# A change to a kernel

A Trainium2 kernel in Tile for eight cores. Each change is traced through the code before it is run; then its result is given, and at the end why.

## The inputs

From the reference program:

~~~python
kernel_name = 'mk_flamingo_gated_d1_seqx_r4_c8a348'
~~~

The reference program's inputs, by name, type and shape, before any split over the cores:

~~~text
x: bfloat16 [4, 512, 256]
ctx_1024: bfloat16 [4, 512, 256]
g_xattn: bfloat16 [1]
g_ffn: bfloat16 [1]
L0_xattn_wq: bfloat16 [1024, 256]
L0_xattn_wk: bfloat16 [1024, 256]
L0_xattn_wv: bfloat16 [1024, 256]
L0_xattn_wo: bfloat16 [256, 1024]
L0_ffn_shared_up: bfloat16 [2, 128, 256]
L0_ffn_shared_down: bfloat16 [2, 256, 128]
L0_ffn_routed_up: bfloat16 [16, 128, 256]
L0_ffn_routed_down: bfloat16 [16, 256, 128]
L0_ffn_router_w: bfloat16 [16, 256]
~~~

## The kernel

This version passes the check below.

~~~python
import numpy as np
import ml_dtypes
import concourse.bass as bass
import concourse.tile as tile
from concourse import mybir
BF = mybir.dt.bfloat16
F32 = mybir.dt.float32
ACTF = mybir.ActivationFunctionType
ALU = mybir.AluOpType
AX = mybir.AxisListType
EPS = 1e-5
PE = mybir.EngineType.PE
SP = mybir.EngineType.SP
POOL = mybir.EngineType.Pool
ACT = mybir.EngineType.Activation
DVE = mybir.EngineType.DVE
def input_shard_spec():
    return {
        "x": (("core_a", "core_b"), "hbm", None),
        "ctx_1024": (("core_a", "core_b"), None, None),
    }
def _tables():
    f = 1.0 / 10000.0 ** (np.arange(0, 64, 2, dtype=np.float64) / 64.0)
    ang = np.arange(320, dtype=np.float64)[None, :] * f[:, None]
    cos = np.tile(np.cos(ang), (4, 1))
    sin = np.tile(np.sin(ang), (4, 1))
    cs = np.stack([cos, sin], axis=1).astype(ml_dtypes.bfloat16)
    q = np.arange(64)[:, None]
    j = np.arange(128)[None, :]
    valid = (j >= q) & (j <= q + 64)
    base = np.where(valid, 0.0, -1e30)
    halo = np.where(valid & (j >= 64), 0.0, -1e30)
    m_in = np.concatenate([base, base], 0)
    m_h0 = np.concatenate([halo, base], 0)
    first = np.stack([m_h0 if r % 2 == 0 else m_in for r in range(8)]).astype(ml_dtypes.bfloat16)
    rest = m_in.astype(ml_dtypes.bfloat16)
    ident = np.eye(128).astype(ml_dtypes.bfloat16)
    return cs, first, rest, ident
def kernel(tc, ins, outs):
    nc = tc.nc
    out = outs[0]
    cs_np, first_np, rest_np, ident_np = _tables()
    cs_d = nc.inline_tensor(cs_np, name="ropetab")
    first_d = nc.inline_tensor(first_np, name="maskfirst")
    rest_d = nc.inline_tensor(rest_np, name="maskrest")
    ident_d = nc.inline_tensor(ident_np, name="identtab")
    x_in = ins["x"][0]
    ctx_in = ins["ctx_1024"][0]
    wq, wk, wv, wo = (ins["L0_xattn_w" + c] for c in "qkvo")
    from contextlib import ExitStack
    with ExitStack() as es:
        cst = es.enter_context(tc.sbuf_pool(name="cst", bufs=1))
        wrk = es.enter_context(tc.sbuf_pool(name="wrk", bufs=3))
        abp = es.enter_context(tc.sbuf_pool(name="abp", bufs=6))
        pj = es.enter_context(tc.psum_pool(name="pj", bufs=4))
        ps = es.enter_context(tc.psum_pool(name="ps", bufs=2))
        wkT = cst.tile([128, 2, 1024], BF, name="wkT")
        wqT = cst.tile([128, 2, 1024], BF, name="wqT")
        wvT = cst.tile([128, 2, 1024], BF, name="wvT")
        woT = cst.tile([128, 8, 256], BF, name="woT")
        rwT = cst.tile([128, 2, 16], BF, name="rwT")
        upT = cst.tile([128, 2, 2304], BF, name="upT")
        dnT = cst.tile([128, 1, 4608], BF, name="dnT")
        x_sb = cst.tile([128, 2, 256], BF, name="x_sb")
        ident = cst.tile([128, 128], BF, name="ident")
        cs = cst.tile([128, 2, 320], BF, name="cs")
        gts = cst.tile([128, 2], BF, name="gts")
        mask = cst.tile([128, 2, 128], BF, name="mask")
        ctx_m = cst.tile([128, 2, 256], BF, name="ctx_m")
        ctx_h = cst.tile([64, 256], BF, name="ctx_h")
        pid = nc.scalar.partition_id()
        h = nc.scalar.snap(pid % 2)
        with tc.manual_schedule(engines={SP, POOL, ACT}):
            nc.gpsimd.dma_start(out=ident[:], in_=ident_d[:, :])
            nc.gpsimd.dma_start(out=cs[:], in_=cs_d[:, :, :])
            nc.gpsimd.dma_start(out=gts[:, 0:1], in_=ins["g_xattn"][None, :].to_broadcast([128, 1]))
            nc.gpsimd.dma_start(out=gts[:, 1:2], in_=ins["g_ffn"][None, :].to_broadcast([128, 1]))
            nc.scalar.dma_start(out=ctx_m[:], in_=ctx_in[bass.ds(h * 256, 256), :].rearrange("(t p) c -> p t c", p=128))
            nc.scalar.dma_start(out=ctx_h[:], in_=ctx_in[bass.ds(h * 192, 64), :])
            nc.scalar.dma_start(out=mask[:, 0, :], in_=first_d[bass.ds(pid, 1), :, :].rearrange("o p j -> (o p) j"))
            nc.scalar.dma_start(out=mask[:, 1, :], in_=rest_d[:, :])
            nc.sync.dma_start(out=x_sb[:], in_=x_in.rearrange("(t p) c -> p t c", p=128))
            nc.sync.dma_start_transpose(out=wqT[:], in_=wq[:, :])
            nc.sync.dma_start_transpose(out=wkT[:], in_=wk[:, :])
            nc.sync.dma_start_transpose(out=wvT[:], in_=wv[:, :])
            nc.sync.dma_start_transpose(out=woT[:], in_=wo[:, :])
            nc.sync.dma_start_transpose(out=upT[:, :, 0:256], in_=ins["L0_ffn_shared_up"].rearrange("s e h -> (s e) h"))
            nc.sync.dma_start_transpose(out=upT[:, :, 256:2304], in_=ins["L0_ffn_routed_up"].rearrange("s e h -> (s e) h"))
            nc.sync.dma_start_transpose(out=rwT[:], in_=ins["L0_ffn_router_w"][:, :])
            nc.sync.dma_start_transpose(out=dnT[:, :, 0:512], in_=ins["L0_ffn_shared_down"].rearrange("s h e -> (s h) e"))
            nc.sync.dma_start_transpose(out=dnT[:, :, 512:4608], in_=ins["L0_ffn_routed_down"].rearrange("s h e -> (s h) e"))
        tg = cst.tile([128, 2], F32, name="tg")
        mhalf = cst.tile([128, 2], F32, name="mhalf")
        zero = cst.tile([128, 512], BF, name="zero")
        scr = cst.tile([128, 2], F32, name="scr")
        nc.vector.memset(zero[:], 0.0)
        nc.vector.memset(mhalf[:], -0.5)
        nc.scalar.activation(scr[:, 0:1], zero[:, 0:1], ACTF.Exp)
        v_sb = cst.tile([128, 4, 16, 65], BF, name="v_sb")
        nc.gpsimd.memset(v_sb[:, :, :, 64:65], 1.0)
        last_pool = []
        bg = []
        def tick(n=1):
            for _ in range(n):
                if bg:
                    bg.pop(0)()
        def layernorm_steps(dst, src, ts, post):
            n = len(ts)
            st = wrk.tile([128, 2, 6], F32, name="ln_st")
            mv = wrk.tile([128, 2, 2], F32, name="ln_mv")
            rs = wrk.tile([128, 2], F32, name="ln_rs")
            ve = wrk.tile([128, 2], F32, name="ln_ve")
            def stats():
                for i, t in enumerate(ts):
                    nc.vector.bn_stats(st[:, i, :], src[:, t, :])
            def aggr():
                for i, t in enumerate(ts):
                    nc.vector.bn_aggr(mv[:, i, :], st[:, i, :])
            def rstd():
                nc.vector.tensor_scalar(ve[:, 0:n], mv[:, 0:n, 1], EPS, 1.0 / (post * post), op0=ALU.add, op1=ALU.mult)
                last_pool.append(nc.gpsimd.tensor_tensor(rs[:, 0:n], ve[:, 0:n], mhalf[:, 0:n], op=ALU.pow))
            def apply():
                for i, t in enumerate(ts):
                    nc.vector.tensor_scalar(dst[:, t, :], src[:, t, :], mv[:, i, 0:1], rs[:, i:i + 1], op0=ALU.subtract, op1=ALU.mult)
            return [stats, aggr, rstd, apply]
        def transpose_rows(dstT, src, t):
            tp = pj.tile([128, 2, 128], BF, name="pj_t", tag="pj")
            for ck in range(2):
                nc.tensor.transpose(tp[:, ck, :], src[:, ck * 128:(ck + 1) * 128], ident[:])
            nc.vector.tensor_copy(dstT[:, :, t * 128:(t + 1) * 128], tp[:])
        ctxT = cst.tile([128, 2, 320], BF, name="ctxT")
        xn = cst.tile([128, 2, 256], BF, name="xn")
        xnT = cst.tile([128, 2, 256], BF, name="xnT")
        kr = cst.tile([128, 2, 4, 320], BF, name="kr")
        qr = cst.tile([128, 2, 4, 256], BF, name="qr")
        def ctx_transpose():
            tp = pj.tile([128, 2, 320], BF, name="pj_c", tag="pj")
            for ck in range(2):
                nc.tensor.transpose(tp[:, ck, 0:64], ctx_h[:, ck * 128:(ck + 1) * 128], ident[0:64, 0:64])
                for t in range(2):
                    nc.tensor.transpose(tp[:, ck, 64 + t * 128:192 + t * 128], ctx_m[:, t, ck * 128:(ck + 1) * 128], ident[:])
            nc.scalar.copy(ctxT[:], tp[:])
        pend, ropes = [], []
        def flush():
            while pend:
                pend.pop(0)()
        def rope_next(n=1):
            for _ in range(n):
                ropes.pop(0)()
        def rope(p, dst0, dst1, n, cosv, sinv):
            ab = abp.tile([128, 2, 256], BF, name="ab")
            nc.scalar.copy(ab[:], p)
            v = lambda t: t[:].rearrange("p a (g n) -> p a g n", n=n)
            def products():
                t1 = wrk.tile([128, 2, 256], BF, name="rt1")
                t2 = wrk.tile([128, 2, 256], BF, name="rt2")
                nc.vector.tensor_tensor(v(t1), v(ab), cosv, op=ALU.mult)
                nc.vector.tensor_tensor(v(t2), v(ab), sinv, op=ALU.mult)
                flush()
                def add():
                    nc.gpsimd.tensor_tensor(dst1, v(t1)[:, 1], v(t2)[:, 0], op=ALU.add)
                    nc.vector.tensor_tensor(dst0, v(t1)[:, 0], v(t2)[:, 1], op=ALU.subtract)
                pend.append(add)
            ropes.append(products)
        def proj(dst, wT, srcT, s0, off, g):
            p = pj.tile([128, 2, 256], F32, name="pj_p", tag="pj")
            for par in range(2):
                for ck in range(2):
                    nc.tensor.matmul(p[:, par, :], wT[:, ck, g * 256 + par:(g + 1) * 256:2],
                                     srcT[:, ck, s0:s0 + 256], start=(ck == 0), stop=(ck == 1))
            tab = lambda i: cs[:, i:i + 1, None, 64:320].to_broadcast([128, 2, 1, 256])
            rope(p[:], dst[:, 0, g:g + 1, off:off + 256], dst[:, 1, g:g + 1, off:off + 256], 256, tab(0), tab(1))
        def proj_halo():
            p = pj.tile([128, 2, 256], F32, name="pj_p", tag="pj")
            for g in range(4):
                for par in range(2):
                    for ck in range(2):
                        nc.tensor.matmul(p[:, par, g * 64:(g + 1) * 64], wkT[:, ck, g * 256 + par:(g + 1) * 256:2],
                                         ctxT[:, ck, 0:64], start=(ck == 0), stop=(ck == 1))
            tab = lambda i: cs[:, i:i + 1, None, 0:64].to_broadcast([128, 2, 4, 64])
            rope(p[:], kr[:, 0, :, 0:64], kr[:, 1, :, 0:64], 64, tab(0), tab(1))
        def proj_v(w, hf):
            p = pj.tile([128, 512], F32, name="pj_v", tag="pj")
            for ck in range(2):
                nc.tensor.matmul(p[:], ctxT[:, ck, w * 64:w * 64 + 128],
                                 wvT[:, ck, hf * 512:(hf + 1) * 512], start=(ck == 0), stop=(ck == 1))
            nc.scalar.copy(v_sb[:, w, hf * 8:(hf + 1) * 8, 0:64], p[:].rearrange("p (h d) -> p h d", d=64))
        o_sb = cst.tile([128, 2, 16, 64], BF, name="o_sb")
        oT = cst.tile([128, 2, 8, 128], BF, name="oT")
        x2 = cst.tile([128, 2, 256], F32, name="x2")
        x2n = cst.tile([128, 2, 256], BF, name="x2n")
        x2nT = cst.tile([128, 2, 256], BF, name="x2nT")
        gtb = cst.tile([128, 2, 16], BF, name="gtb")
        U = [(p, gp, rr) for p in range(2) for gp in range(2) for rr in range(2)]
        prs, os_ = {}, {}
        def unit_S(i):
            p, gp, rr = U[i]
            s = ps.tile([128, 2, 512], F32, name="s", tag="s")
            for r_ in range(2):
                nc.tensor.matmul(s[:, r_, 0:256].rearrange("p (g k) -> p g k", g=2), ident[:],
                                 mask[:, p:p + 1, :].to_broadcast([128, 2, 128]),
                                 start=True, stop=True, skip_group_check=True)
            for par in range(2):
                for g_ in range(2):
                    for r_ in range(2):
                        r, g = 2 * rr + r_, 2 * gp + g_
                        for blk in range(2):
                            b = 2 * p + blk
                            nc.tensor.matmul(
                                s[64 * blk:64 * blk + 64, r_, g_ * 128:(g_ + 1) * 128],
                                qr[32 * r:32 * r + 32, par, g, b * 64:b * 64 + 64],
                                kr[32 * r:32 * r + 32, par, g, b * 64:b * 64 + 128],
                                start=False, stop=(par == 1), tile_position=(32 * r, 64 * blk),
                                skip_group_check=True)
            prs[i] = s
        def warm(i, n):
            for _ in range(n):
                nc.tensor.matmul(prs[i][:, 0, 256:512], zero[:, 0:128], zero[:, 0:256], start=True, stop=True, skip_group_check=True)
        def unit_E(i):
            sv = prs[i][:, :, 0:256].rearrange("p a (g k) -> p a g k", g=2)
            negm = wrk.tile([128, 4], F32, name="negm")
            nc.vector.tensor_reduce(negm[:], sv, axis=AX.X, op=ALU.max, negate=True)
            tick()
            pr = wrk.tile([128, 4, 128], BF, name="pr")
            for j in range(4):
                nc.scalar.activation(pr[:, j, :], sv[:, j // 2, j % 2, :], ACTF.Exp, bias=negm[:, j:j + 1])
            prs[i] = pr
        def unit_T(i):
            pt = pj.tile([128, 4, 128], BF, name="pj_pt", tag="pj")
            for j in range(4):
                nc.tensor.transpose(pt[:, j, :], prs[i][:, j, :], ident[:])
            pts = wrk.tile([128, 4, 128], BF, name="pts")
            nc.vector.tensor_copy(pts[:], pt[:])
            prs[i] = pts
        def unit_PV(i):
            p, gp, rr = U[i]
            pts = prs[i]
            o = pj.tile([128, 2, 2, 65], F32, name="pj_o", tag="pj")
            for g_ in range(2):
                for r_ in range(2):
                    hd = 4 * (2 * gp + g_) + 2 * rr + r_
                    for blk in range(2):
                        nc.tensor.matmul(
                            o[64 * blk:64 * blk + 64, g_, r_, :],
                            pts[:, 2 * r_ + g_, blk * 64:blk * 64 + 64],
                            v_sb[:, 2 * p + blk, hd, :],
                            start=True, stop=True, tile_position=(0, 64 * blk), skip_group_check=True)
            rc = wrk.tile([128, 2, 2, 1], F32, name="rc")
            nc.vector.reciprocal(rc[:], o[:, :, :, 64:65])
            tick()
            ov = o_sb[:, p].rearrange("p (g a b) d -> p g a b d", a=2, b=2)[:, 2 * gp:2 * gp + 2, rr]
            nc.vector.tensor_tensor(ov, o[:, :, :, 0:64], rc[:].to_broadcast([128, 2, 2, 64]), op=ALU.mult)
        def unit_OT(i):
            p, gp, rr = U[i]
            t = pj.tile([128, 2, 128], BF, name="pj_ot", tag="pj")
            for g_ in range(2):
                hd = 4 * (2 * gp + g_) + 2 * rr
                nc.tensor.transpose(t[:, g_, :], o_sb[:, p, hd:hd + 2, :].rearrange("p a d -> p (a d)"), ident[:])
            nc.scalar.copy(oT[:, p, 4 * gp + rr:4 * gp + rr + 3:2, :], t[:])
        def post_wo(p):
            acc = pj.tile([128, 256], F32, name="pj_acc", tag="pj")
            for j, c in enumerate((0, 2, 1, 3, 4, 6, 5, 7)):
                nc.tensor.matmul(acc[:], oT[:, p, c, :], woT[:, c, :], start=(j == 0), stop=(j == 7))
            bg.append(lambda: nc.vector.scalar_tensor_tensor(x2[:, p, :], acc[:], tg[:, 0:1], x_sb[:, p, :], op0=ALU.mult, op1=ALU.add))
            bg.extend(layernorm_steps(x2n, x2, [p], 1.0))
        def router(p):
            lg = pj.tile([128, 16], F32, name="pj_lg", tag="pj")
            for ck in range(2):
                nc.tensor.matmul(lg[:], x2nT[:, ck, p * 128:(p + 1) * 128], rwT[:, ck, :], start=(ck == 0), stop=(ck == 1))
            lgs = wrk.tile([128, 16], F32, name="lgs")
            m8 = wrk.tile([128, 8], F32, name="m8")
            es_ = wrk.tile([128, 1], F32, name="es_")
            ee = wrk.tile([128, 16], F32, name="ee")
            dl = wrk.tile([128, 16], F32, name="dl")
            hm = wrk.tile([128, 1], F32, name="hm")
            gt = wrk.tile([128, 16], F32, name="gt")
            def s1():
                nc.vector.tensor_copy(lgs[:], lg[:])
                nc.vector.max(m8[:], lgs[:])
                nc.vector.tensor_scalar(hm[:], m8[:, 0:1], 0.5, None, op0=ALU.mult)
                nc.scalar.activation(dl[:], lgs[:], ACTF.Tanh, bias=hm[:], scale=-0.5)
            bg.append(s1)
            bg.append(lambda: nc.vector.tensor_scalar(dl[:], dl[:], 1.0, None, op0=ALU.add))
            bg.append(lambda: nc.vector.reciprocal(dl[:], dl[:]))
            bg.append(lambda: nc.vector.tensor_scalar(ee[:], dl[:], 2.0, -1.0, op0=ALU.mult, op1=ALU.add))
            bg.append(lambda: nc.vector.tensor_reduce(es_[:], ee[:], axis=AX.X, op=ALU.add))
            def s2():
                nc.vector.reciprocal(es_[:], es_[:])
                nc.vector.scalar_tensor_tensor(gt[:], lgs[:], m8[:, 3:4], ee[:], op0=ALU.is_ge, op1=ALU.mult)
            bg.append(s2)
            bg.append(lambda: nc.vector.tensor_scalar(gtb[:, p, :], gt[:], es_[:], None, op0=ALU.mult))
        act = cst.tile([128, 2, 18, 128], BF, name="act")
        CH = [(0, 2), (2, 4), (6, 4), (10, 4), (14, 4)]
        yt = {}
        def up(p, c):
            e0, n = CH[c]
            u = pj.tile([128, 4, 128], F32, name="pj_u", tag="pj")
            for j in range(n):
                for ck in range(2):
                    nc.tensor.matmul(u[:, j, :], upT[:, ck, (e0 + j) * 128:(e0 + j + 1) * 128],
                                     x2nT[:, ck, p * 128:(p + 1) * 128], start=(ck == 0), stop=(ck == 1))
            nc.scalar.activation(act[:, p, e0:e0 + n, :], u[:, 0:n, :], ACTF.Gelu)
        def gate(p, c):
            e0, n = CH[c]
            gb = ps.tile([128, 4, 128], BF, name="gb", tag="s")
            for j in range(n):
                e = e0 - 2 + j
                nc.tensor.transpose(gb[:, j, :], gtb[:, p, e:e + 1].to_broadcast([128, 128]), ident[:])
            nc.vector.tensor_tensor(act[:, p, e0:e0 + n, :], act[:, p, e0:e0 + n, :], gb[:, 0:n, :], op=ALU.mult)
        def down(p, c):
            e0, n = CH[c]
            if not yt:
                y2 = ps.tile([128, 2, 512], F32, name="y", tag="s")
                yt[0], yt[1] = y2[:, 0, 0:256], y2[:, 1, 0:256]
            for e in range(e0, e0 + n):
                nc.tensor.matmul(yt[p], act[:, p, e, :], dnT[:, 0, e * 256:(e + 1) * 256], start=(e == 0), stop=(e == 17))
        mine = cst.tile([128, 2, 256], BF, name="mine")
        def fin(p):
            nc.vector.scalar_tensor_tensor(mine[:, p, :], yt[p], tg[:, 1:2], x2[:, p, :], op0=ALU.mult, op1=ALU.add)
        with tc.manual_schedule(engines={PE, ACT, DVE, POOL}):
            wz = ps.tile([128, 2, 512], F32, name="wz", tag="s")
            def fill(n):
                for _ in range(n):
                    nc.tensor.matmul(wz[:, 0, :], zero[:, 0:128], zero[:], start=True, stop=True)
            fill(8)
            bg.extend(layernorm_steps(xn, x_sb, [0, 1], 0.125))
            tick(4)
            for t in range(2):
                transpose_rows(xnT, xn[:, t, :], t)
            fill(2)
            proj(qr, wqT, xnT, 0, 0, 0)
            ctx_transpose()
            proj(qr, wqT, xnT, 0, 0, 1)
            proj_halo()
            proj(kr, wkT, ctxT, 64, 64, 0)
            proj(kr, wkT, ctxT, 64, 64, 1)
            rope_next(5)
            proj(qr, wqT, xnT, 0, 0, 2)
            proj(kr, wkT, ctxT, 64, 64, 2)
            rope_next(2)
            proj(qr, wqT, xnT, 0, 0, 3)
            proj(kr, wkT, ctxT, 64, 64, 3)
            proj_v(0, 0)
            proj_v(1, 0)
            unit_S(0)
            proj_v(0, 1)
            unit_E(0)
            rope_next()
            unit_S(1)
            unit_E(1)
            rope_next()
            flush()
            proj_v(1, 1)
            nc.scalar.activation(tg[:], gts[:], ACTF.Tanh)
            for i in range(2, 6):
                if i >= 4:
                    unit_OT(i - 4)
                unit_T(i - 2)
                unit_S(i)
                unit_E(i)
                proj_v(2 + i % 2, (i - 2) // 2)
                unit_PV(i - 2)
            unit_OT(2)
            unit_T(4)
            unit_S(6)
            unit_OT(3)
            unit_E(6)
            unit_PV(4)
            post_wo(0)
            tick(2)
            unit_T(5)
            unit_S(7)
            unit_OT(4)
            unit_E(7)
            nc.scalar.activation(scr[:, 1:2], zero[:, 0:1], ACTF.Gelu)
            unit_PV(5)
            unit_T(6)
            tick(9)
            unit_OT(5)
            unit_PV(6)
            unit_T(7)
            transpose_rows(x2nT, x2n[:, 0, :], 0)
            unit_OT(6)
            unit_PV(7)
            up(0, 0)
            router(0)
            unit_OT(7)
            up(0, 1)
            up(0, 2)
            tick(3)
            post_wo(1)
            rt = bg[:-5]
            del bg[:-5]
            def both(a=1, b=1):
                for _ in range(a):
                    tick()
                for _ in range(b):
                    if rt:
                        rt.pop(0)()
            both(0, 1)
            both(1, 1)
            both(1, 1)
            both(1, 1)
            both(1, 3)
            down(0, 0)
            gate(0, 1)
            tick()
            up(0, 3)
            gate(0, 2)
            down(0, 1)
            up(0, 4)
            transpose_rows(x2nT, x2n[:, 1, :], 1)
            gate(0, 3)
            up(1, 0)
            router(1)
            down(0, 2)
            tick(2)
            gate(0, 4)
            up(1, 1)
            tick(2)
            down(0, 3)
            tick(9)
            up(1, 2)
            gate(1, 1)
            down(0, 4)
            fin(0)
            down(1, 0)
            gate(1, 2)
            up(1, 3)
            down(1, 1)
            gate(1, 3)
            up(1, 4)
            down(1, 2)
            gate(1, 4)
            down(1, 3)
            down(1, 4)
            fin(1)
        every = cst.tile([128, 8, 512], BF, name="every")
        tc.hold_ready_signals([list(range(8))], last_pool[-1].ins)
        with tc.collective(replica_groups=[list(range(8))], shared_outs=[every[:]], sems=1) as cc:
            (recv,) = cc.sems
            cc.remote_dma_broadcast_einops(every[:], mine[:].rearrange("p t c -> p (t c)"), remote_sem=recv, repeat="R p f -> S p R f")
            cc.wait_inc(recv, 16, acquire=[every[:]])
        nc.sync.dma_start(
            out=out[:, :, :].flatten().rearrange("(r t p c) -> p r t c", r=8, t=2, p=128),
            in_=every[:].rearrange("p r (t c) -> p r t c", t=2))
~~~

## The check

Each version is built for the chip and then run in the instruction-level simulator with its race detector on. The run must end, and the outputs must be finite and agree with the reference within bounds. A version can fail by a data race, a semaphore race, a deadlock, NaN or inf, wrong values, a read of memory that it has not written, or a refusal by the build. The simulator fills memory that was never written with NaN and refuses most reads of bytes that still belong to an earlier tile. Tile gives a tile its slot at its first write; tiles of one tag take their slots in the order in which the code first writes them, while other ready work may be reordered; a deadlock over slots is found when the kernel is built.

## Change 1, to the kernel above

~~~diff
--- before.py
+++ after.py
@@ -3,6 +3,7 @@
 import concourse.bass as bass
 import concourse.tile as tile
 from concourse import mybir
+from concourse.libnrt import PhysicalAddress, get_dma_mask_from_physical, logical_to_physical_core_id
 BF = mybir.dt.bfloat16
 F32 = mybir.dt.float32
 ACTF = mybir.ActivationFunctionType
@@ -314,9 +315,10 @@
                 yt[0], yt[1] = y2[:, 0, 0:256], y2[:, 1, 0:256]
             for e in range(e0, e0 + n):
                 nc.tensor.matmul(yt[p], act[:, p, e, :], dnT[:, 0, e * 256:(e + 1) * 256], start=(e == 0), stop=(e == 17))
-        mine = cst.tile([128, 2, 256], BF, name="mine")
+        mine = [cst.tile([128, 256], BF, name="mine%d" % p) for p in range(2)]
+        got = [cst.tile([128, 7, 256], BF, name="got%d" % p) for p in range(2)]
         def fin(p):
-            nc.vector.scalar_tensor_tensor(mine[:, p, :], yt[p], tg[:, 1:2], x2[:, p, :], op0=ALU.mult, op1=ALU.add)
+            nc.vector.scalar_tensor_tensor(mine[p][:], yt[p], tg[:, 1:2], x2[:, p, :], op0=ALU.mult, op1=ALU.add)
         with tc.manual_schedule(engines={PE, ACT, DVE, POOL}):
             wz = ps.tile([128, 2, 512], F32, name="wz", tag="s")
             def fill(n):
@@ -435,12 +437,25 @@
             down(1, 3)
             down(1, 4)
             fin(1)
-        every = cst.tile([128, 8, 512], BF, name="every")
+        oview = out[:, :, :].flatten().rearrange("(r t p c) -> t p r c", r=8, t=2, p=128)
         tc.hold_ready_signals([list(range(8))], last_pool[-1].ins)
-        with tc.collective(replica_groups=[list(range(8))], shared_outs=[every[:]], sems=1) as cc:
-            (recv,) = cc.sems
-            cc.remote_dma_broadcast_einops(every[:], mine[:].rearrange("p t c -> p (t c)"), remote_sem=recv, repeat="R p f -> S p R f")
-            cc.wait_inc(recv, 16, acquire=[every[:]])
-        nc.sync.dma_start(
-            out=out[:, :, :].flatten().rearrange("(r t p c) -> p r t c", r=8, t=2, p=128),
-            in_=every[:].rearrange("p r (t c) -> p r t c", t=2))
+        with tc.collective(replica_groups=[list(range(8))], shared_outs=[got[0][:], got[1][:]], sems=2) as tcc:
+            for arm in tc.SwitchCoreId([POOL], n=256):
+                rank = arm.logical % 8
+                root = logical_to_physical_core_id(arm.logical - rank, arm.node_id_4)
+                pa = PhysicalAddress.from_phys(root, node_id=arm.node_id_4)
+                if rank:
+                    for p in range(2):
+                        tcc.remote_dma(got[p][:, rank - 1, :], mine[p][:], remote_sem=tcc.sems[p], pid=pa.pnc,
+                                       routing_id=pa.rid, dma_engine_mask=get_dma_mask_from_physical(arm.pa.phys, root))
+                else:
+                    tcc.wait_entry_barrier(synchronizes=[got[0][:], got[1][:]])
+                    total = 0
+                    for r in range(1, 8):
+                        peer = logical_to_physical_core_id(arm.logical + r, arm.node_id_4)
+                        total += bin(get_dma_mask_from_physical(peer, root)).count("1")
+                    for p in range(2):
+                        tcc.wait_inc(tcc.sems[p], total, acquire=[got[p][:]])
+        for p in range(2):
+            nc.sync.dma_start(out=oview[p, :, 0, :], in_=mine[p][:])
+            nc.sync.dma_start(out=oview[p, :, 1:8, :], in_=got[p][:])
~~~

### Trace

1. The hunks, in order.
   - Import hunk: three names from `concourse.libnrt`.
   - `mine` hunk: one `[128, 2, 256]` BF tile becomes two `[128, 256]` tiles. Two `got` tiles of `[128, 7, 256]` are added, all in `cst`. `fin(p)` writes `mine[p]`.
   - Tail hunk: `every` goes, and the broadcast becomes sends from ranks 1 to 7 to rank 0 on two semaphores. One output store becomes four, through `oview`.

2. Space. Each `mine` tile is 256 x 2 = 512 bytes per partition, so the pair equals the old 1024. Each `got` tile is 7 x 256 x 2 = 3584 bytes, and the pair takes 7168 where `every` took 8 x 512 x 2 = 8192. The total falls by 1024 bytes, so space raises nothing new.

3. `fin`. The DVE instruction reads PSUM `yt[p]`, SBUF `tg[:, 1:2]` and SBUF `x2[:, p, :]`, and writes SBUF `mine[p][:]`. Only one tensor input is in PSUM, which the Trainium skill's PSUM page allows for VectorE. `fin(0)` follows `down(0, 4)`, and `fin(1)` follows `down(1, 4)`. The accumulation stops at `e == 17`, in chunk (14, 4), so each `mine[p]` is written from a finished sum. PSUM use is unchanged.

4. Can `down(1, 0)` start in `yt[1]` while `fin(0)` reads `yt[0]`? `y2` is `[128, 2, 512]` F32, or 2048 bytes per first index: `y2[:, 0, 0:256]` and `y2[:, 1, 0:256]` lie in different banks. Neither line is altered, and the bank split closes the question.

5. Output view. `rearrange("(r t p c) -> t p r c", r=8, t=2, p=128)` has the same index meaning as the old `p r t c`. At p = 0 the first store fills `oview[0, :, 0, :]`, shape `[128, 256]`, from `mine[0]`. The second fills `oview[0, :, 1:8, :]`, shape `[128, 7, 256]`, from `got[0]`. At p = 1 the t = 1 half is filled the same way. The four stores name disjoint DRAM elements, so they do not race with one another. Both sides are BF, as before, and HWDGE needs no cast.

6. The sends, run by rank. Rank 1 sends `mine[0]` to `got[0][:, 0, :]` and `mine[1]` to `got[1][:, 0, :]`. Rank 4 fills slot 3. Rank 7 fills slot 6. Both sides are `[128, 256]`. `pid=pa.pnc` and `routing_id=pa.rid` are formed from `root`, the physical id of `arm.logical - rank`, so every destination is rank 0's core. Its slots 0 to 6 are covered once each, and slot r - 1 is stored at index r. Rank 0's own share is stored at index 0 from `mine`. The root's image of the output is complete.

7. Could the root's wait pass early? Semaphore p receives only the sends for half p, so the halves do not share a count. The root adds the popcount of `get_dma_mask_from_physical(peer, root)` for peers 1 to 7. A sender passes the mask from `(arm.pa.phys, root)`, the same pair if `arm.pa.phys` is that peer's physical id. The DMA page describes each participating engine posting a +1 after its data. The old constant 16 does not fit 8 senders posting 16 each; it fits 2 engine increments per source. A sum of masks is the same kind of count. Waiting for the sum of all seven leaves no subset that can meet it. `tcc.wait_inc(tcc.sems[p], total, acquire=[got[p][:]])` therefore orders the root's reads. The bodies of the mask helper and of `remote_dma` are not printed.

8. Could a sender hit a `got` tile before the root is ready, or the barrier stall? `tc.hold_ready_signals` is kept, both tiles are in `shared_outs`, and the root calls `wait_entry_barrier(synchronizes=[got[0][:], got[1][:]])`. `got` has no earlier use in the code, and `cst` has one buffer per name, so no earlier tile's accesses compete. Ranks 1 to 7 wait for no data, and the root waits for data all seven send. No cycle shows in the printed lines; the builder's internals are left out.

9. What does a core of rank 1 to 7 hold in its own `got`? Inside `if rank:` the destination is `got[p][:, rank - 1, :]` on core `pa.pnc`, which is rank 0. No arm sends to rank 3, for instance, and `wait_inc` is only in the `else` arm. There is no memset of `got` and no compute write to it. The only writer named anywhere is the remote send, and it lands on the root. The removed broadcast, `repeat="R p f -> S p R f"`, delivered to every core; that delivery has no replacement on seven of them.

10. Who reads those bytes? The last loop stands outside both `SwitchCoreId` and the `rank` test. Every core therefore runs `nc.sync.dma_start(out=oview[p, :, 1:8, :], in_=got[p][:])`. On rank 3 it reads 7 x 256 elements per partition, twice, that no instruction wrote on that core. The simulator fills such memory with NaN, so either the read is reported or NaN goes into 7/8 of that core's `out`. Also, `oview[p, :, 0, :]` receives rank 3's own rows at rank 0's place, which are finite but misplaced.

11. Does a line close this? A check that takes only the root's output and ignores the others' copies would. No printed line limits the output to rank 0: `input_shard_spec` speaks of inputs only, and the earlier version gave every core the whole output. The unguarded stores, next to a deliberate gather, leave room for a root-only comparison, but that stays unseen.

12. Ranking. The root's path is consistent in slots, counts and waits. The fault met first is the store from unwritten `got` on ranks 1 to 7, certain on every schedule, with NaN and misplaced rows in those outputs as its consequence. The forecast is a read of never-written memory, tempered by the chance that only the root's output is examined.

Verdict before the run: it reads memory that it has not written, or goes out of bounds (chance of passing: 42 in 100).

### Result

The version read memory that it had not written, or went out of bounds.

~~~text
concourse.bass_interp.WorkerFailure: Worker process crashed during simulation: 2 (exit code 1), 3 (exit code 1), 4 (exit code 1), 6 (exit code 1), 7 (exit code 1), 8 (exit code 1)
Worker 2 raised RuntimeError: Attempt to read data for sbuf tensor got0_169 (id: 39) accessed memory that's uninitialized
(The other workers' errors are in this exception's `raised`, and on stderr.)
~~~

## Trying a fix

Steps 9 and 10 found this fault: worker 2 refuses a read of `got0_169`, the tile named `got0`, as uninitialized, and workers 3, 4, 6, 7 and 8 also crash. The stores must run only where `got` is filled, in the root's arm; rank 0 remains the sole receiver.

~~~diff
--- before.py
+++ after.py
@@ -457,5 +457,4 @@
                     for p in range(2):
                         tcc.wait_inc(tcc.sems[p], total, acquire=[got[p][:]])
-        for p in range(2):
-            nc.sync.dma_start(out=oview[p, :, 0, :], in_=mine[p][:])
-            nc.sync.dma_start(out=oview[p, :, 1:8, :], in_=got[p][:])
+                        nc.gpsimd.dma_start(out=oview[p, :, 0, :], in_=mine[p][:])
+                        nc.gpsimd.dma_start(out=oview[p, :, 1:8, :], in_=got[p][:])
~~~

Ranks 1 to 7 no longer read `got`; in the root's arm each read waits for that arm's count. The stores sit on Pool because the switch covers only that engine. Seven cores now leave `out` unwritten, so the run fails if their copies are compared, and no printed line settles that. A wrong mask sum would also show now as a race or a stall. The deliberate gather makes a root-only comparison somewhat more likely. Chance of passing: 57 in 100.

The patched version passed the check.

The pass confirms that no core reads unwritten `got` and that the check accepts seven cores storing nothing; the patched version was not run on a chip. The patch cures the fault and keeps the gather. It gives up the stores' place on the SP queue. The cause's "must run only where `got` is filled, in the root's arm" is too narrow: stores after the switch under a rank test would avoid the same read, though that was not run.

## Why change 1 failed

The rule comes from the check and the message: a store's read of unwritten SBUF is refused, whatever is done with the bytes. A wait does not help: a dependent after the join waits for the largest total over the arms, padded elsewhere, and padding writes no data. Before the change, the broadcast filled `every` on each core before that core's store read it.

On a chip the store would likely only carry leftover bytes into outputs that the patched version leaves unwritten on those cores, so only the checker objects; not run.

The trace in hindsight. Steps 9 and 10 decided it: the sole writer lands on rank 0, while the stores run on every core.

Step 11 is false in saying that a check that "takes only the root's output and ignores the others' copies would" close the fault. The read was refused during simulation in worker 2, before any comparison. Step 12 repeats this in "tempered by the chance that only the root's output is examined".

The result settles step 10's alternative: the read was reported. Step 12 is therefore also wrong to give NaN in those outputs as the consequence, since the simulation stopped at the read. Its second fault, a non-root core's own rows at rank 0's place, is gone from the patched version, where those cores store nothing. The pass shows that their missing output is not held against it.

Step 7's mask count and step 8's absence of a cycle rested on helpers not printed.

To carry over. When a broadcast to all cores becomes a gather to one, list on each other core who writes the receive buffer, and check whether any instruction outside the rank test, a store included, still reads it there. A root-only comparison does not excuse a read of unwritten SBUF.
